# A change to a kernel

A Trainium2 kernel in raw Bass. Each change is traced through the code before it is run; then its result is given, and at the end why.

## The inputs

From the reference program:

~~~python
kernel_name = 'mk_xattn_ffn_d1_seqx_r2_e5b600'
~~~

The reference program's inputs, by name, type and shape:

~~~text
x: float32 [16, 224, 512]
ctx_768: float32 [16, 750, 384]
mask_BxS2_bk0: bool [16, 750]
L0_xattn_W_q: float32 [512, 512]
L0_xattn_W_k: float32 [384, 512]
L0_xattn_W_v: float32 [384, 512]
L0_xattn_W_o: float32 [512, 512]
L0_xattn_b_o: float32 [512]
L0_ffn_Wr: float32 [512, 8]
L0_ffn_W1: float32 [8, 512, 2048]
L0_ffn_W2: float32 [8, 2048, 512]
~~~

## The kernel

This version passes the check below. Parts that the changes do not touch are left out, as marked.

~~~python
from contextlib import ExitStack
import concourse.bass as bass
from concourse import mybir
F32 = mybir.dt.float32
F32R = mybir.dt.float32r
I32 = mybir.dt.int32
U32 = mybir.dt.uint32
U8 = mybir.dt.uint8
ALU = mybir.AluOpType
ACT = mybir.ActivationFunctionType
AX = mybir.AxisListType
B, S, D = 16, 224, 512
SK, DC = 750, 384
H, DH = 8, 64
E, F = 8, 2048
NTOK = B * S
CAP = 1120
R = 112
NT = NTOK // R
KC = 125
NKEY = 2 * KC
DCH, CCH = D // 128, DC // 128
# ... lines 23 to 28 left out
CAPT = (CAP + 127) // 128
BLK = 3
NBLK = CAPT // BLK
FCH = F // 128
ZCOLS = 128
NDUMP = CAPT * 128
def f32(ap):
    return ap.bitcast(F32)
def wait_unless_first(engine, sem, value):
    if not isinstance(value, int) or value > 0:
        engine.wait_ge(sem, value)
def held(engine, passed, sem, value):
    engine.wait_ge(sem, value)
    engine.sem_inc(passed, 1)
def preamble(nc, T, A):
    with ExitStack() as ctx:
# ... lines 45 to 47 left out
        sem = lambda n: ctx.enter_context(nc.semaphore(n))
        b_in, mask_in, cleared, ident_done = sem("b_in"), sem("mask_in"), sem("cleared"), sem("ident_done")
# ... lines 50 to 52 left out
        def _(sp):
# ... lines 54 to 59 left out
        def _(pool):
# ... lines 61 to 68 left out
        def _(dve):
# ... lines 70 to 82 left out
        def _(pe):
# ... lines 84 to 140 left out
def attention_short(nc, T, A):
    with ExitStack() as ctx:
        def sb(name, shape, dt=F32):
            return ctx.enter_context(nc.sbuf_tensor(name, shape, dt))
        def psum(name):
            return ctx.enter_context(nc.psum_tensor(name, [128, 512], F32))
        def sem(name):
            return ctx.enter_context(nc.semaphore(name))
# ... lines 149 to 151 left out
        xn2 = sb("xn2", [R, TP, D])
        xT = [sb(f"xT_{k}", [128, DCH, TP * R], F32R) for k in ("hi", "lo")]
        cT = [sb(f"cT_{k}", [128, CCH, TP * KC], F32R) for k in ("hi", "lo")]
        qz = [[sb(f"q{h}_{k}", [128, 2, TP * R], F32R) for k in ("hi", "lo")] for h in range(2)]
        kT = [sb(f"k_{k}", [128, 2, TP * KC], F32R) for k in ("hi", "lo")]
        v_sb = [sb(f"v_{k}", [KC, TP, HP, 192], F32R) for k in ("hi", "lo")]
        P = sb("probs", [R, 4, 2, NKEY])
        pT = [sb(f"pT_{k}", [KC, 2, 2 * S], F32R) for k in ("hi", "lo")]
        oT = [sb(f"oT_{k}", [128, HP, TP * R], F32R) for k in ("hi", "lo")]
# ... lines 161 to 180 left out
        passed = sem("passed")
# ... lines 182 to 202 left out
        def _(sp):
# ... lines 204 to 232 left out
        def _(pool):
# ... lines 234 to 240 left out
            def iteration(p, nxt):
# ... lines 242 to 244 left out
                for u in range(NU):
# ... lines 246 to 248 left out
                    nc.gpsimd.tensor_tensor(P[:, u % 4], P[:, u % 4], rsum[:, u % 4, :].unsqueeze(2).to_broadcast([R, 2, NKEY]),
                                            ALU.mult).then_inc(normed, 1)
# ... lines 251 to 263 left out
        def _(act):
            def split_hi(p, nxt, kind, i):
                act.wait_ge(proj_mm, ring(p, nxt, kind, i) + 1)
                src = bank(p, nxt, kind, i)
                if kind == "fx":
                    nc.scalar.activation(xT[0][:, i, :], src[:, 0:TP * R], ACT.Copy).then_inc(proj_hi, 1)
                elif kind == "fc":
                    nc.scalar.activation(cT[0][:, i, :], src[:, 0:TP * KC], ACT.Copy).then_inc(proj_hi, 1)
                elif kind == "v":
                    nc.scalar.activation(v_sb[0][:, i, :, 0:64], v_half(src, 0), ACT.Copy)
                    nc.scalar.activation(v_sb[0][:, i, :, 128:192], v_half(src, 1), ACT.Copy).then_inc(proj_hi, 1)
                elif kind == "q":
                    nc.scalar.activation(qz[0][0][0:64, i % 2, :], src[0:64, 0:TP * R], ACT.Copy)
                    nc.scalar.activation(qz[1][0][64:128, i % 2, :], src[64:128, 0:TP * R], ACT.Copy).then_inc(proj_hi, 1)
                else:
                    nc.scalar.activation(kT[0][:, i % 2, :], src[:, 0:TP * KC], ACT.Copy).then_inc(proj_hi, 1)
            def iteration(p, nxt):
                for kind, i in split_steps(nxt):
# ... lines 282 to 290 left out
                    elif kind == "t":
                        act.wait_ge(t_mm, NU * p + i + 1)
                        nc.scalar.activation(pT[0][:, i % 2, :], psT[i % 2][0:KC, 0:2 * S], ACT.Copy).then_inc(pt_hi, 1)
                    elif kind == "o" and i % 2:
                        j, hp, b = i // 2, i // 4, (i // 2) % 2
                        act.wait_ge(o_mm, NU // 2 * p + j + 1)
                        nc.scalar.activation(oT[0][:, hp, b * S:(b + 1) * S], psO[j % 2][:, 0:S], ACT.Copy).then_inc(o_hi, 1)
            def split_weight(name):
                at, n = PARTS[name]
                for c in range(at, at + n):
                    act.wait_ge(w_in[c % NS], 16 * (c // NS + 1))
                    nc.scalar.activation(T["w_hi"][:, c, :], ring_slots[c % NS], ACT.Copy).then_inc(w_hi, 1)
# ... lines 303 to 314 left out
        def _(dve):
            def split_lo(p, nxt, kind, i):
# ... lines 317 to 330 left out
                nc.vector.tensor_tensor(o, a, f32(h), ALU.subtract).then_inc(proj_done, 1)
# ... lines 332 to 349 left out
            def mask_bias(n):
                dve.wait_ge(m_in, 32 * n)
                nc.vector.tensor_scalar(mb[:], m_sb[:], 1.0, BIG, ALU.subtract, ALU.mult).then_inc(mbias, 1)
                dve.wait_ge(mbias, n)
            def tail_stats(p, nxt, t):
# ... lines 355 to 357 left out
                nc.vector.tensor_tensor(xr[:, t, :], bank(p, nxt, "wo", t)[0:R, :], xr[:, t, :], ALU.add).then_inc(proj_done, 1)
# ... lines 359 to 362 left out
            def tail_apply(p, t):
                dve.wait_ge(rs2_done, TP * p + t + 1)
                nc.vector.tensor_scalar(xn2[:, t, :], xr[:, t, :], mv2[:, t, 0:1], rs2[:, t:t + 1],
                                        ALU.subtract, ALU.mult).then_inc(xn2_done, 1)
            def iteration(p, nxt):
                for kind, i in steps(nxt):
# ... lines 369 to 388 left out
                    elif kind == "t":
                        dve.wait_ge(pt_hi, NU * p + i + 1)
                        nc.vector.tensor_tensor(pT[1][:, i % 2, :], psT[i % 2][0:KC, 0:2 * S], f32(pT[0][:, i % 2, :]),
                                                ALU.subtract).then_inc(pt_lo, 1)
                    elif kind == "o" and i % 2:
                        j, hp, b = i // 2, i // 4, (i // 2) % 2
                        dve.wait_ge(o_hi, NU // 2 * p + j + 1)
                        nc.vector.tensor_tensor(oT[1][:, hp, b * S:(b + 1) * S], psO[j % 2][:, 0:S],
                                                f32(oT[0][:, hp, b * S:(b + 1) * S]), ALU.subtract).then_inc(o_lo, 1)
# ... lines 398 to 423 left out
            def split_weight(name):
                at, n = PARTS[name]
                for c in range(at, at + n):
                    dve.wait_ge(w_hi, c + 1)
                    nc.vector.tensor_tensor(T["w_lo"][:, c, :], ring_slots[c % NS], f32(T["w_hi"][:, c, :]),
                                            ALU.subtract).then_inc(w_lo, 1)
# ... lines 430 to 439 left out
        def _(pe):
            ident = T["ident"]
            def product(out, stationary, moving, n, first=True, last=True):
                for c in range(n):
                    for j, (a, b) in enumerate(((0, 0), (0, 1), (1, 0))):
                        mm = nc.tensor.matmul(out, stationary(a, c), moving(b, c), start=first and c == 0 and j == 0,
                                              stop=last and c == n - 1 and j == 2, skip_group_check=True)
                return mm
# ... lines 448 to 547 left out
        for it in range(2):
            out += [("s", h, it), ("pT", h, it), ("o", h, it)]
    for it in range(2):
        out += [("oT", 0, it), ("wo", 0, it), ("x2T", 0, it), ("lg", 0, it)]
    return out
def attention_general(nc, T, A):
    with ExitStack() as ctx:
        def sb(name, shape, dt=F32):
            return ctx.enter_context(nc.sbuf_tensor(f"g_{name}", shape, dt))
        def sem(name):
            return ctx.enter_context(nc.semaphore(f"g_{name}"))
        NK, HALF = SK // KC, SK // 2
# ... lines 560 to 562 left out
        x_sb, xr, xn2, c_sb = sb("x", [R, 2, D]), sb("xr", [R, 2, D]), sb("xn2", [R, 2, D]), sb("c", [KC, NK, DC])
        m_sb, mb, P = sb("m", [R, SK], U8), sb("mask_bias", [R, SK]), sb("probs", [R, SK])
        xT, cT = sb("xT", [128, DCH, 2 * R]), sb("cT", [128, CCH, SK])
# ... lines 566 to 573 left out
        passed = sem("passed")
# ... lines 575 to 580 left out
        def _(sp):
# ... lines 582 to 586 left out
            with sp.Fori(0, B) as b:
# ... lines 588 to 593 left out
                sp.dma_start(m_sb[:], A["mask"][bass.ds(b, 1), :].partition_broadcast(R)).then_inc(m_in, 16)
# ... lines 595 to 597 left out
                sp.dma_start(rows(A["xn2"]), xn2[:]).then_inc(xn2_out, 16)
# ... lines 599 to 601 left out
        def _(pool):
            def rstd(n, cols, v, r):
                pool.wait_ge(var, n)
                nc.gpsimd.tensor_tensor(r, v, T["eps"][0:R, 0:cols], ALU.add).then_inc(eps, 1)
                pool.wait_ge(eps, n)
                nc.gpsimd.tensor_tensor(r, r, T["mhalf"][0:R, 0:cols], ALU.pow).then_inc(rs_done, 1)
# ... lines 608 to 612 left out
        def _(act):
# ... lines 614 to 618 left out
        def _(dve):
            dve.sem_inc(taken, 1)
            with dve.Fori(0, B) as b:
                done = [0]
                def then(ins):
                    done[0] += 1
                    ins.then_inc(step, 1)
                    held(dve, passed, step, GSTEPS * b + done[0])
# ... lines 627 to 634 left out
                for it in range(2):
                    nc.vector.tensor_scalar(x_sb[:, it, :], x_sb[:, it, :], mv[:, it, 0:1], rs[:, it:it + 1],
                                            ALU.subtract, ALU.mult).then_inc(xn_done, 1)
# ... lines 638 to 640 left out
                for n, (kind, i, it) in enumerate(ORDER):
# ... lines 642 to 676 left out
                    elif kind == "wo":
                        nc.vector.tensor_tensor(xr[:, it, :], ps[0][0:R, :], xr[:, it, :], ALU.add).then_inc(x2_done, 1)
# ... lines 679 to 682 left out
                        nc.vector.tensor_scalar(xn2[:, it, :], xr[:, it, :], mv[:, it, 0:1], rs[:, it:it + 1],
                                                ALU.subtract, ALU.mult).then_inc(xn2_done, 1)
# ... lines 685 to 693 left out
        def _(pe):
            ident = T["ident"]
            def product(out, stationary, moving, n):
                for c in range(n):
                    mm = nc.tensor.matmul(out, stationary(c), moving(c), start=c == 0, stop=c == n - 1)
                return mm
            pe.wait_ge(w_in, 64)
            with pe.Fori(0, B) as b:
                for n, (kind, i, it) in enumerate(ORDER):
                    pe.wait_ge(taken, 1 + TAKEN * b + sum(k != "wo" for k, _, _ in ORDER[:n]))
# ... lines 704 to 726 left out
                            mm = nc.tensor.matmul(ps[k][0:R, 0:HALF], qT[:, mine], kT[:, k * HALF:(k + 1) * HALF], start=True, stop=True)
                    elif kind == "pT":
                        for j in range(NK):
                            at = j % (NK // 2) * R
                            mm = nc.tensor.transpose(ps[j // (NK // 2)][0:KC, at:at + R], P[:, j * KC:(j + 1) * KC], ident[0:R, 0:R])
                    elif kind == "o":
                        mm = product(ps[0][0:R, 0:DH], lambda c: pT[:, c, :], lambda c: v_sb[:, c, i * DH:(i + 1) * DH], NK)
                    elif kind in ("oT", "x2T"):
                        src = o_sb if kind == "oT" else xn2
                        for c in range(DCH):
                            mm = nc.tensor.transpose(ps[0][:, c * R:(c + 1) * R], src[:, it, c * 128:(c + 1) * 128], ident[0:R, 0:R])
                    elif kind == "wo":
                        mm = product(ps[0][0:R, :], lambda c: oT[:, c, :], lambda c: wo[:, c, :], DCH)
                    else:
                        mm = product(ps[0][0:R, 0:E], lambda c: x2T[:, c, :], lambda c: T["wr"][:, c, :], DCH)
                    mm.then_inc(made, 1)
def over_experts(ap):
    return ap.rearrange("p e t -> p t e")
def each_expert(ap):
    return ap.unsqueeze(1).to_broadcast([R, E, NT])
def each_token(ap):
# ... lines 748 to 757 stand in the diff
BEFORE = 5
def piece(T, k, pair, j):
    if j < 2:
        return T["w1"][k][:, 2 * j:2 * j + 2, pair * 256:(pair + 1) * 256]
    return T["w2"][k][:, 2 * pair + j - 2, :]
def staged(T, pair, j):
    s = T["stage"][:, pair % 2, j, :]
    return s.rearrange("p (c f) -> p c f", c=2) if j < 2 else s
def load_pair(sp, T, A, e, pair):
    w = A["w1"][bass.ds(e, 1)].rearrange("o (c p) f -> p (o c) f", p=128)
    sp.dma_start(T["stage"][:, pair % 2, 0:2, :].rearrange("p j (c f) -> p (j c) f", c=2),
                 w[:, :, pair * 256:(pair + 1) * 256]).then_inc(T["w_in"][pair % 2], 16)
    w = A["w2"][bass.ds(e, 1)].rearrange("o (c p) n -> p (o c) n", p=128)
    sp.dma_start(T["stage"][:, pair % 2, 2:4, :], w[:, 2 * pair:2 * pair + 2, :]).then_inc(T["w_in"][pair % 2], 16)
def split_pair_hi(act, nc, T, e, pair, j):
    act.wait_ge(T["w_in"][pair % 2], 32 * (WPAIRS // 2 * e + pair // 2 + 1))
    nc.scalar.activation(piece(T, 0, pair, j), staged(T, pair, j), ACT.Copy).then_inc(T["w_hi_done"], 1)
def split_pair_lo(engine, T, e, pair, j):
    engine.wait_ge(T["w_hi_done"], PIECES * (WPAIRS * e + pair) + j + 1)
    engine.tensor_tensor(piece(T, 1, pair, j), staged(T, pair, j), f32(piece(T, 0, pair, j)), ALU.subtract).then_inc(T["w_lo_done"], 1)
def router(nc, T, A):
    with ExitStack() as ctx:
        def sb(name, shape, dt=F32):
            return ctx.enter_context(nc.sbuf_tensor(name, shape, dt))
        def sem(name):
            return ctx.enter_context(nc.semaphore(name))
# ... lines 784 to 786 left out
        iota_i, iota_t, dump_i = sb("iota_i", [R, 128], I32), sb("iota_t_i", [R, CAPT], I32), sb("dump_i", [128, CAPT], I32)
        red, cnt, over = sb("red", [R, 4, NT]), sb("cnt", [R, E]), sb("over", [1, 2])
        more = sb("more_f", [1, E, NBLK])
# ... lines 790 to 794 left out
        def _(sp):
            for pair in range(EARLY):
                load_pair(sp, T, A, 0, pair)
            sp.wait_ge(T["dump_cleared"], 16 * CAPT)
        @block.gpsimd
        def _(pool):
            nc.gpsimd.iota(rank_i[:], pattern=[[-1, E], [0, NT]], base=E, channel_multiplier=0).then_inc(iotas, 1)
            nc.gpsimd.iota(id_i[:], pattern=[[R, NT]], base=0, channel_multiplier=1).then_inc(iotas, 1)
            nc.gpsimd.iota(iota_i[:], pattern=[[1, 128]], base=0, channel_multiplier=0).then_inc(iotas, 1)
            nc.gpsimd.iota(iota_t[:], pattern=[[1, CAPT]], base=0, channel_multiplier=0).then_inc(iotas, 1)
            nc.gpsimd.iota(dump_i[:], pattern=[[128, CAPT]], base=NTOK, channel_multiplier=1).then_inc(iotas, 1)
            nc.gpsimd.memset(T["ones_m"][:], 1.0).then_inc(consts, 1)
            nc.gpsimd.memset(T["after"][:], 1.0).then_inc(consts, 1)
            nc.gpsimd.memset(T["not_first"][:], 1.0).then_inc(consts, 1)
# ... lines 809 to 811 left out
            nc.gpsimd.memset(T["not_first"][:, :, 0:1], 0.0).then_inc(consts, 1)
# ... lines 813 to 816 left out
        def _(dve):
            done = [0]
            def then(ins):
                done[0] += 1
                ins.then_inc(step, 1)
                dve.wait_ge(step, done[0])
# ... lines 823 to 825 left out
            nc.vector.tensor_copy(T["iota"][:], iota_i[:])
            nc.vector.tensor_copy(T["iota_t"][:], iota_t[:])
            nc.vector.tensor_copy(T["dump"][:], dump_i[:])
            nc.vector.tensor_copy(T["vals"][:, :, :, 0], each_expert(id_i[:]))
            nc.vector.memset(T["vals"][:, :, :, 3], 1.0)
            then(nc.vector.tensor_reduce(red[:, 0, :], over_experts(logits[:]), AX.X, ALU.max))
            nc.vector.tensor_tensor(z[:], logits[:], each_expert(red[:, 0, :]), ALU.subtract).then_inc(shifted, 1)
# ... lines 833 to 847 left out
            then(nc.vector.tensor_tensor(T["has"][:], sel[:, 0], sel[:, 1], ALU.add))
            then(nc.vector.tensor_tensor(T["gate"][:], probs[:], T["has"][:], ALU.mult))
            nc.vector.tensor_copy(T["gate_hi"][:], T["gate"][:])
            nc.vector.tensor_copy(T["keep"][:], T["has"][:])
            then(nc.vector.tensor_reduce(cnt[:], T["has"][:], AX.X, ALU.add))
            nc.vector.tensor_copy(T["vals"][:, :, :, 1], f32(T["gate_hi"][:]))
            nc.vector.tensor_tensor(T["vals"][:, :, :, 2], T["gate"][:], f32(T["gate_hi"][:]), ALU.subtract)
# ... lines 855 to 859 left out
            nc.vector.tensor_copy(T["more"][:], more[:].rearrange("p e k -> p (e k)"))
# ... lines 861 to 863 left out
        def _(act):
# ... lines 865 to 870 left out
        def _(pe):
# ... lines 872 to 874 left out
def threshold(nc, T):
    with ExitStack() as ctx:
        def sb(name, shape, dt=F32):
            return ctx.enter_context(nc.sbuf_tensor(name, shape, dt))
        def sem(name):
            return ctx.enter_context(nc.semaphore(name))
        low, cand, bit, add_i = sb("low", [R, E], I32), sb("cand", [R, E], I32), sb("bit", [R, E], I32), sb("add_i", [R, E], I32)
        take, cnt, quota = sb("take", [R, E]), sb("tcnt", [R, E]), sb("quota", [R, E])
        ge, above, tie, before = sb("ge", [R, E, NT]), sb("above", [R, E, NT]), sb("tie", [R, E, NT]), sb("before_t", [R, E, NT])
# ... lines 884 to 889 left out
        def _(dve):
            def then(ins, at):
                ins.then_inc(step, 1)
                dve.wait_ge(step, at)
            then(nc.vector.memset(low[:], 0), 1)
            then(nc.vector.memset(bit[:], 1 << (BITS - 1)), 2)
            with dve.Fori(0, BITS) as i:
                at = SETUP + PER * i
                then(nc.vector.tensor_tensor(cand[:], low[:], bit[:], ALU.bitwise_or), at + 1)
                then(nc.vector.tensor_tensor(ge[:], T["gate"][:], each_token(cand[:].bitcast(F32)), ALU.is_ge), at + 2)
                then(nc.vector.tensor_tensor(ge[:], ge[:], T["has"][:], ALU.mult), at + 3)
                nc.vector.tensor_reduce(cnt[:], ge[:], AX.X, ALU.add).then_inc(part, 1)
# ... lines 902 to 908 left out
            then(nc.vector.tensor_tensor(above[:], T["gate"][:], least, ALU.is_gt), n + 1)
            then(nc.vector.tensor_tensor(above[:], above[:], T["has"][:], ALU.mult), n + 2)
            then(nc.vector.tensor_tensor(tie[:], T["gate"][:], least, ALU.is_equal), n + 3)
            then(nc.vector.tensor_tensor(tie[:], tie[:], T["has"][:], ALU.mult), n + 4)
            nc.vector.tensor_reduce(cnt[:], above[:], AX.X, ALU.add).then_inc(part, 1)
            dve.wait_ge(counted, BITS + 1)
            then(nc.vector.tensor_scalar(quota[:], ps[0:R, 0:E], -1.0, float(CAP), ALU.mult, ALU.add), n + 5)
            then(nc.vector.tensor_tensor_scan(flat(before[:]), flat(T["not_first"][:]), flat(tie[:]), 0.0, ALU.mult, ALU.add), n + 6)
            nc.vector.tensor_tensor(before[:], before[:], tie[:], ALU.subtract).then_inc(part, 1)
            dve.wait_ge(ranked, 1)
            then(nc.vector.tensor_tensor(ge[:], ps[0:R, 0:E * NT].rearrange("p (e t) -> p e t", e=E), each_token(quota[:]), ALU.is_lt), n + 7)
            then(nc.vector.tensor_tensor(tie[:], tie[:], ge[:], ALU.mult), n + 8)
            then(nc.vector.tensor_tensor(T["keep"][:], above[:], tie[:], ALU.add), n + 9)
        @block.tensor
        def _(pe):
            with pe.Fori(0, BITS + 1) as i:
                pe.wait_ge(part, i + 1)
                nc.tensor.matmul(ps[0:R, 0:E], T["ones_m"][:], cnt[:], start=True, stop=True).then_inc(counted, 1)
            pe.wait_ge(part, BITS + 2)
            nc.tensor.matmul(ps[0:R, 0:E * NT], T["after"][:], flat(tie[:]), start=True, stop=False)
            nc.tensor.matmul(ps[0:R, 0:E * NT], T["ones_m"][:], flat(before[:]), start=False, stop=True).then_inc(ranked, 1)
        @block.gpsimd
        def _(pool):
            pool.wait_ge(step, SETUP + PER * BITS + 9)
        @block.scalar
        def _(act):
            act.wait_ge(step, SETUP + PER * BITS + 9)
        @block.sync
# ... lines 937 to 942 stand in the diff
    with ExitStack() as ctx:
        def sb(name, shape, dt=F32):
            return ctx.enter_context(nc.sbuf_tensor(name, shape, dt))
        def psum(name):
            return ctx.enter_context(nc.psum_tensor(name, [128, 512], F32))
# ... lines 948 to 1127 stand in the diff
            nc.vector.tensor_tensor(before[:], before[:], T["keep"][:], ALU.subtract).then_inc(marks, 1)
            for bank in (*psH, psY[BLK - 1]):
                s = nc.vector.memset(bank[:], 0.0)
            s.then_inc(cleared, 1)
            dve.wait_ge(placed, 1)
            pos = psI[0:R, 0:E * NT].rearrange("p (e t) -> p e t", e=E)
            nc.vector.tensor_copy(pos_i[:, 0], pos).then_inc(prep, 1)
            dve.wait_ge(prep, 2)
            nc.vector.tensor_scalar(pos_i[:, 1], pos_i[:, 0], 7, None, ALU.logical_shift_right).then_inc(prep, 1)
            dve.wait_ge(prep, 3)
            nc.vector.tensor_copy(T["slot_tile"][:], pos_i[:, 1])
            nc.vector.tensor_scalar(pos_i[:, 0], pos_i[:, 0], 127, None, ALU.bitwise_and).then_inc(prep, 1)
            dve.wait_ge(prep, 4)
            nc.vector.tensor_copy(before[:], pos_i[:, 0]).then_inc(prep, 1)
            dve.wait_ge(prep, 5)
            nc.vector.scalar_tensor_tensor(out=flat(before[:]), in0=flat(before[:]), scalar=1.0, in1=flat(T["keep"][:]),
                                           op0=ALU.add, op1=ALU.mult).then_inc(prep, 1)
# ... lines 1145 to 1163 stand in the diff
                for c in chunks:
                    for j, (a, b) in enumerate(((0, 0), (0, 1), (1, 0))):
# ... lines 1166 to 1175 stand in the diff
                    m = tile_rows(k, t)
# ... lines 1177 to 1245 stand in the diff
        "ident": sb("ident", [128, 128]), "ones": sb("ones", [128, 1]), "mhalf": sb("mhalf", [128, TP]), "eps": sb("eps", [128, TP]),
        "minus_one": sb("minus_one", [128, 2]),
        "flag": sb("flag", [1, 1], I32), "logits": sb("logits", [R, E, NT]),
# ... lines 1249 to 1258 stand in the diff
    }
def expert_weights(nc, T, ctx):
    T["w1"] = [ctx.enter_context(nc.sbuf_tensor(f"w1_{k}", [128, DCH, F], F32R)) for k in ("hi", "lo")]
    T["w2"] = [ctx.enter_context(nc.sbuf_tensor(f"w2_{k}", [128, FCH, D], F32R)) for k in ("hi", "lo")]
    T["stage"] = ctx.enter_context(nc.sbuf_tensor("stage", [128, 2, PIECES, 512], F32))
    T["w_in"] = [ctx.enter_context(nc.semaphore(f"w_in{i}")) for i in range(2)]
    T["w_hi_done"], T["w_lo_done"] = (ctx.enter_context(nc.semaphore(f"w_split_{k}")) for k in ("hi", "lo"))
def flag_value(nc, T):
    return nc.values_load(T["flag"][0:1, 0:1], min_val=0, max_val=1, skip_runtime_bounds_check_because="it is a comparison's result")
def build(nc, x, ctx, mask, wq, wk, wv, wo, bo, wr, w1, w2, out):
    A = dict(x=x.rearrange("b s d -> (b s) d"), ctx=ctx, mask=mask.bitcast(U8).rearrange("(b k) -> b k", b=B), wq=wq, wk=wk, wv=wv, wo=wo,
             bo=bo, wr=wr, w1=w1, w2=w2, out=out)
    A["xn2"] = nc.dram_tensor("xn2_rows", [NTOK, D], F32, kind="Internal").ap()
    with ExitStack() as stack:
        T = persistent(nc, stack)
        T["dump_cleared"] = stack.enter_context(nc.semaphore("dump_cleared"))
        with ExitStack() as att:
            sb = lambda name, shape, dt=F32: att.enter_context(nc.sbuf_tensor(name, shape, dt))
            T["w_hi"], T["w_lo"] = sb("w_hi", [128, WCH, D], F32R), sb("w_lo", [128, WCH, D], F32R)
            T["bias"], T["wr"] = sb("bias", [R, D]), sb("wr", [128, DCH, E])
            T["zrow"] = sb("zrow", [128, ZCOLS])
# ... lines 1280 to 1311 left out
~~~

## The check

Each version is built for the chip and then run in the instruction-level simulator with its race detector on. The run must end, and the outputs must be finite and agree with the reference within bounds. A version can fail by a data race, a semaphore race, a deadlock, NaN or inf, wrong values, a read of memory that it has not written, or a refusal by the build. The simulator fills memory that was never written with NaN and refuses most reads of bytes that still belong to an earlier tile.

## Change 1, to the kernel above

~~~diff
--- before.py
+++ after.py
@@ -748,10 +748,8 @@
     return ap.unsqueeze(2).to_broadcast([R, E, NT])
 def flat(ap):
     return ap.rearrange("p e t -> p (e t)")
-STEPS = NBLK * FCH
 PIECES = 4
 WPAIRS = FCH // 2
-QUART = NT // 4
 EARLY = 2
 EARLY_LO = 1
 POOL_PAIRS = 4
@@ -937,6 +935,11 @@
         def _(sp):
             sp.wait_ge(step, SETUP + PER * BITS + 9)
 TILES = ((0, 1, 8), (2, 3, 7), (4, 5, 6))
+NBLOCKS = E * NBLK
+GROUP = 4
+GROUPS = NT // GROUP
+SLOT_STEPS = 5
+TURN_AT = 8
 def tile_rows(k, t):
     return min(128, CAP - TILES[k][t] * 128)
 def experts(nc, T, A):
@@ -948,180 +951,159 @@
         def sem(name):
             return ctx.enter_context(nc.semaphore(name))
         w1, w2 = T["w1"], T["w2"]
-        xg, xT = sb("xg", [128, BLK, D]), [sb(f"xgT_{k}", [128, DCH, BLK * 128], F32R) for k in ("hi", "lo")]
+        xg, ys = T["xg"], T["ys"]
+        xT = [[sb(f"xgT{i}_{k}", [128, DCH, BLK * 128], F32R) for k in ("hi", "lo")] for i in range(2)]
         hT = [sb(f"hT_{k}", [128, 2, BLK * 128], F32R) for k in ("hi", "lo")]
-        ys = sb("ys", [128, BLK, D])
-        onehot, moves = sb("onehot", [R, 2, QUART, 128], F32R), sb("moves", [R, NT, CAPT, 4], F32R)
-        eq_t, before, pos_i = sb("eq_t", [R, NT, CAPT]), sb("before", [R, E, NT]), sb("pos_i", [R, 2, E, NT], I32)
+        onehot, moves = sb("onehot", [R, 2, GROUP, 128], F32R), sb("moves", [R, NT, CAPT, 4], F32R)
+        eq_t = sb("eq_t", [R, NT, CAPT])
+        before, pos_i = T["before"], T["pos_i"]
         slot, gsum = sb("slot", [128, CAPT, 4]), sb("gsum", [128, 3, CAPT])
-        gid = [sb(f"gid_{k}", [128, CAPT], I32) for k in ("next", "now")]
-        sid = [sb(f"sid_{k}", [128, CAPT], I32) for k in ("next", "now")]
-        gate = [sb(f"slot_gate_{k}", [128, CAPT]) for k in ("next", "now")]
+        gid = [sb(f"gid{i}", [128, CAPT], I32) for i in range(2)]
+        sid = [sb(f"sid{i}", [128, CAPT], I32) for i in range(2)]
+        gate = [sb(f"slot_gate{i}", [128, CAPT]) for i in range(2)]
         psY, psH, psX, psI = [psum(f"psY{i}") for i in range(BLK)], [psum("psH0"), psum("psH1")], [psum("psX0"), psum("psX1")], psum("psI")
         gathered, scattered = sem("gathered"), sem("scattered")
         x_mm, x_hi, x_lo = sem("x_mm"), sem("x_hi"), sem("x_lo")
         h_mm, h_hi, h_lo = sem("h_mm"), sem("h_hi"), sem("h_lo")
         y_mm, y_done = sem("y_mm"), sem("y_done")
         marks, placed, prep = sem("marks"), sem("placed"), sem("prep")
-        moves_done, onehot_done, slot_mm, slot_step, slots_next, slots_now = (
-            sem("moves_done"), sem("onehot_done"), sem("slot_mm"), sem("slot_step"), sem("slots_next"), sem("slots_now"))
-        eq_done, passed, cleared = sem("eq_done"), sem("passed"), sem("y_cleared")
-        SLOT_STEPS = 5
+        eq_done, moves_done, onehot_done, slot_mm, slot_step, slots_ready = (
+            sem("eq_done"), sem("moves_done"), sem("onehot_done"), sem("slot_mm"), sem("slot_step"), sem("slots_ready"))
+        cleared = sem("y_cleared")
         block = ctx.enter_context(nc.Block())
         def cols(k):
             return sum(tile_rows(k, t) for t in range(BLK))
-        def refresh(e, k, f):
-            if isinstance(e, int) and e == 0 and k == 0:
-                return (BEFORE + f // 2, 2 * (f % 2)) if f < 2 * (WPAIRS - BEFORE) else None
-            if k == NBLK - 1 and f >= 2:
-                return (f - 2) // 2, 2 * (f % 2)
+        def refresh(n, f):
+            e, k = divmod(n, NBLK)
+            if n == 0:
+                return (0, BEFORE + f // 2, 2 * (f % 2)) if f < 2 * (WPAIRS - BEFORE) else None
+            if k == NBLK - 1 and f >= 2 and e + 1 < E:
+                return e + 1, (f - 2) // 2, 2 * (f % 2)
             if k == 0 and f < 2:
-                return WPAIRS - 1, 2 * f
+                return e, WPAIRS - 1, 2 * f
             return None
+        def turned(n, f):
+            return f - TURN_AT if n + 1 < NBLOCKS and 0 <= f - TURN_AT < DCH else None
         @block.sync
         def _(sp):
-            def load(e, pair):
-                sp.wait_ge(T["w_lo_done"], PIECES * (WPAIRS * e + pair - 1))
-                load_pair(sp, T, A, e, pair)
-            for pair in range(EARLY, WPAIRS):
-                load(0, pair)
-            with sp.Fori(1, E) as e:
-                for pair in range(WPAIRS):
-                    load(e, pair)
+            for e in range(E):
+                for pair in range(EARLY if e == 0 else 0, WPAIRS):
+                    sp.wait_ge(T["w_lo_done"], PIECES * (WPAIRS * e + pair - 1))
+                    load_pair(sp, T, A, e, pair)
             sp.wait_ge(scattered, 16 * CAPT * E)
         @block.gpsimd
         def _(pool):
-            def gather(k, ids, sem, value):
-                held(pool, passed, sem, value)
+            def gather(n):
+                e, k = divmod(n, NBLK)
+                if k == 0:
+                    pool.wait_ge(slots_ready, e + 1)
+                if n:
+                    pool.wait_ge(x_mm, DCH * n)
                 for t in range(BLK):
-                    n = tile_rows(k, t)
-                    c = TILES[k][t]
+                    m, c = tile_rows(k, t), TILES[k][t]
                     nc.gpsimd.indirect_dma_start(
-                        out=xg[0:n, t, :], out_offset=None, in_=A["xn2"],
-                        in_offset=bass.IndirectOffsetOnAxis(ap=ids[0:n, c:c + 1].bitcast(U32), axis=0)).then_inc(gathered, 16)
-            def scatter(e, k):
-                held(pool, passed, y_done, CAPT * e + BLK * (k + 1))
+                        out=xg[0:m, t, :], out_offset=None, in_=A["xn2"],
+                        in_offset=bass.IndirectOffsetOnAxis(ap=gid[e % 2][0:m, c:c + 1].bitcast(U32), axis=0)).then_inc(gathered, 16)
+            def scatter(n):
+                e, k = divmod(n, NBLK)
                 for t in range(BLK):
-                    n = tile_rows(k, t)
-                    c = TILES[k][t]
+                    m, c = tile_rows(k, t), TILES[k][t]
+                    pool.wait_ge(y_done, BLK * n + t + 1)
                     nc.gpsimd.indirect_dma_start(
-                        out=A["out"], out_offset=bass.IndirectOffsetOnAxis(ap=sid[1][0:n, c:c + 1].bitcast(U32), axis=0),
-                        in_=ys[0:n, t, :], in_offset=None, compute_op=ALU.add).then_inc(scattered, 16)
-            def expert(e, nxt):
-                pool.wait_ge(slots_now, e + 1)
-                gather(1, gid[1], x_mm, DCH * (NBLK * e + 1))
-                gather(2, gid[1], x_mm, DCH * (NBLK * e + 2))
-                scatter(e, 0)
-                if nxt:
-                    pool.wait_ge(slots_next, e + 2)
-                    gather(0, gid[0], x_mm, DCH * (NBLK * e + 3))
-                scatter(e, 1)
-                scatter(e, 2)
+                        out=A["out"], out_offset=bass.IndirectOffsetOnAxis(ap=sid[e % 2][0:m, c:c + 1].bitcast(U32), axis=0),
+                        in_=ys[0:m, t, :], in_offset=None, compute_op=ALU.add).then_inc(scattered, 16)
             for pair in range(EARLY_LO, POOL_PAIRS):
                 for j in range(PIECES):
                     split_pair_lo(nc.gpsimd, T, 0, pair, j)
-            gather(0, gid[0], slots_next, 1)
-            expert(0, True)
-            with pool.Fori(1, E - 1) as e:
-                expert(e, True)
-            expert(E - 1, False)
+            gather(0)
+            gather(1)
+            for n in range(NBLOCKS):
+                if n + 2 < NBLOCKS:
+                    gather(n + 2)
+                scatter(n)
         @block.scalar
         def _(act):
-            def split_x(n, k):
-                for c in range(DCH):
-                    act.wait_ge(x_mm, DCH * n + c + 1)
-                    nc.scalar.activation(xT[0][:, c, 0:cols(k)], psX[c % 2][:, 0:cols(k)], ACT.Copy).then_inc(x_hi, 1)
-            def expert(e, nxt):
-                for k in range(NBLK):
-                    for f in range(FCH):
-                        act.wait_ge(h_mm, STEPS * e + FCH * k + f + 1)
-                        nc.scalar.activation(hT[0][:, f % 2, 0:cols(k)], psH[f % 2][:, 0:cols(k)], ACT.Relu).then_inc(h_hi, 1)
-                        r = refresh(e, k, f)
-                        if r and (k == 0 or nxt):
-                            wait_unless_first(act, y_mm, STEPS * e if k == 0 else STEPS * e + FCH * k + 2 * r[0] + 2)
-                            for j in (r[1], r[1] + 1):
-                                split_pair_hi(act, nc, T, e if k == 0 else e + 1, r[0], j)
-                    if k < NBLK - 1 or nxt:
-                        split_x(NBLK * e + k + 1, (k + 1) % NBLK)
+            def split_x(n, c):
+                m = cols(n % NBLK)
+                act.wait_ge(x_mm, DCH * n + c + 1)
+                nc.scalar.activation(xT[n % 2][0][:, c, 0:m], psX[c % 2][:, 0:m], ACT.Copy).then_inc(x_hi, 1)
             for pair in range(EARLY, BEFORE):
                 for j in range(PIECES):
                     split_pair_hi(act, nc, T, 0, pair, j)
-            split_x(0, 0)
-            expert(0, True)
-            with act.Fori(1, E - 1) as e:
-                expert(e, True)
-            expert(E - 1, False)
+            for c in range(DCH):
+                split_x(0, c)
+            for n in range(NBLOCKS):
+                m = cols(n % NBLK)
+                for f in range(FCH):
+                    act.wait_ge(h_mm, FCH * n + f + 1)
+                    nc.scalar.activation(hT[0][:, f % 2, 0:m], psH[f % 2][:, 0:m], ACT.Relu).then_inc(h_hi, 1)
+                    c = turned(n, f)
+                    if c is not None:
+                        split_x(n + 1, c)
+                    r = refresh(n, f)
+                    if r:
+                        if n and r[2]:
+                            act.wait_ge(y_mm, FCH * n + f - 1)
+                        for j in (r[2], r[2] + 1):
+                            split_pair_hi(act, nc, T, r[0], r[1], j)
         @block.vector
         def _(dve):
-            def split_x(n, k):
-                for c in range(DCH):
-                    dve.wait_ge(x_hi, DCH * n + c + 1)
-                    nc.vector.tensor_tensor(xT[1][:, c, 0:cols(k)], psX[c % 2][:, 0:cols(k)], f32(xT[0][:, c, 0:cols(k)]),
-                                            ALU.subtract).then_inc(x_lo, 1)
+            def split_x(n, c):
+                m = cols(n % NBLK)
+                dve.wait_ge(x_hi, DCH * n + c + 1)
+                nc.vector.tensor_tensor(xT[n % 2][1][:, c, 0:m], psX[c % 2][:, 0:m], f32(xT[n % 2][0][:, c, 0:m]),
+                                        ALU.subtract).then_inc(x_lo, 1)
+            def slot_tiles(e):
+                if e:
+                    dve.wait_ge(moves_done, e)
+                nc.vector.tensor_tensor(eq_t[:], T["iota_t"][:].unsqueeze(1).to_broadcast([R, NT, CAPT]),
+                                        T["slot_tile"][:, e, :].unsqueeze(2).to_broadcast([R, NT, CAPT]),
+                                        ALU.is_equal).then_inc(eq_done, 1)
             def slot_moves(e):
-                nc.vector.tensor_tensor(eq_t[:], T["iota_t"][:].unsqueeze(1).to_broadcast([R, NT, CAPT]),
-                                        T["slot_tile"][:, bass.ds(e, 1), :].rearrange("p o t -> p (o t)").unsqueeze(2)
-                                        .to_broadcast([R, NT, CAPT]), ALU.is_equal).then_inc(eq_done, 1)
                 dve.wait_ge(eq_done, e + 1)
+                if e:
+                    dve.wait_ge(slot_mm, GROUPS * e)
                 nc.vector.tensor_tensor(moves[:], eq_t[:].unsqueeze(3).to_broadcast([R, NT, CAPT, 4]),
-                                        T["vals"][:, bass.ds(e, 1), :, :].rearrange("p o t v -> p (o t) v").unsqueeze(2)
-                                        .to_broadcast([R, NT, CAPT, 4]), ALU.mult).then_inc(moves_done, 1)
+                                        T["vals"][:, e, :, :].unsqueeze(2).to_broadcast([R, NT, CAPT, 4]),
+                                        ALU.mult).then_inc(moves_done, 1)
             def slot_onehot(e, q):
-                if q >= 2:
-                    dve.wait_ge(slot_mm, 4 * e + q - 1)
-                nc.vector.tensor_tensor(onehot[:, q % 2], T["iota"][:].unsqueeze(1).to_broadcast([R, QUART, 128]),
-                                        T["slot_row"][:, bass.ds(e, 1), q * QUART:(q + 1) * QUART]
-                                        .rearrange("p o t -> p (o t)").unsqueeze(2).to_broadcast([R, QUART, 128]),
+                if GROUPS * e + q >= 2:
+                    dve.wait_ge(slot_mm, GROUPS * e + q - 1)
+                nc.vector.tensor_tensor(onehot[:, q % 2], T["iota"][:].unsqueeze(1).to_broadcast([R, GROUP, 128]),
+                                        T["slot_row"][:, e, q * GROUP:(q + 1) * GROUP].unsqueeze(2).to_broadcast([R, GROUP, 128]),
                                         ALU.is_equal).then_inc(onehot_done, 1)
             def slot_ids(e):
                 def then(ins, at):
                     ins.then_inc(slot_step, 1)
                     dve.wait_ge(slot_step, SLOT_STEPS * e + at)
-                dve.wait_ge(slot_mm, 4 * e + 4)
+                dve.wait_ge(slot_mm, GROUPS * (e + 1))
+                if e >= 2:
+                    dve.wait_ge(scattered, 16 * CAPT * (e - 1))
                 then(nc.vector.tensor_copy(slot[:], psI[:, 0:CAPT * 4].rearrange("p (a v) -> p a v", v=4)), 1)
-                nc.vector.tensor_copy(gid[0][:], slot[:, :, 0])
-                nc.vector.tensor_tensor(gate[0][:], slot[:, :, 1], slot[:, :, 2], ALU.add)
+                nc.vector.tensor_copy(gid[e % 2][:], slot[:, :, 0])
+                nc.vector.tensor_tensor(gate[e % 2][:], slot[:, :, 1], slot[:, :, 2], ALU.add)
                 then(nc.vector.tensor_tensor(gsum[:, 0, :], slot[:, :, 3], T["dump"][:], ALU.mult), 2)
                 then(nc.vector.tensor_tensor(gsum[:, 1, :], T["dump"][:], gsum[:, 0, :], ALU.subtract), 3)
                 then(nc.vector.tensor_tensor(gsum[:, 2, :], gsum[:, 1, :], slot[:, :, 0], ALU.add), 4)
-                then(nc.vector.tensor_copy(sid[0][:], gsum[:, 2, :]), 5)
-                nc.vector.tensor_copy(slot[:, :, 0], slot[:, :, 3]).then_inc(slots_next, 1)
-            def slots_take_over(e):
-                dve.wait_ge(slots_next, e + 1)
-                wait_unless_first(dve, scattered, 16 * CAPT * e)
-                nc.vector.tensor_copy(gid[1][:], gid[0][:])
-                nc.vector.tensor_copy(sid[1][:], sid[0][:])
-                nc.vector.tensor_copy(gate[1][:], gate[0][:]).then_inc(slots_now, 1)
-            def y_out(e, k):
-                dve.wait_ge(y_mm, STEPS * e + FCH * (k + 1))
-                dve.wait_ge(slots_now, e + 1)
-                wait_unless_first(dve, scattered, 16 * (CAPT * e + BLK * k))
+                then(nc.vector.tensor_copy(sid[e % 2][:], gsum[:, 2, :]), 5)
+                nc.vector.tensor_copy(slot[:, :, 0], slot[:, :, 3]).then_inc(slots_ready, 1)
+            def y_out(n):
+                e, k = divmod(n, NBLK)
+                dve.wait_ge(y_mm, FCH * (n + 1))
                 for t in range(BLK):
-                    n, c = tile_rows(k, t), TILES[k][t]
-                    nc.vector.tensor_scalar(ys[0:n, t, :], psY[t][0:n, :], gate[1][0:n, c:c + 1], None, ALU.mult).then_inc(y_done, 1)
-            def expert(e, nxt):
-                for k in range(NBLK):
-                    for f in range(FCH):
-                        n = cols(k)
-                        dve.wait_ge(h_hi, STEPS * e + FCH * k + f + 1)
-                        nc.vector.scalar_tensor_tensor(out=hT[1][:, f % 2, 0:n], in0=psH[f % 2][:, 0:n], scalar=0.0,
-                                                       in1=f32(hT[0][:, f % 2, 0:n]), op0=ALU.max, op1=ALU.subtract).then_inc(h_lo, 1)
-                        r = refresh(e, k, f)
-                        if r and (k == 0 or nxt):
-                            for j in (r[1], r[1] + 1):
-                                split_pair_lo(nc.vector, T, e if k == 0 else e + 1, r[0], j)
-                        if k == 0 and f == 8:
-                            slots_take_over(e)
-                        if k == 1 and nxt:
-                            if f == 1:
-                                slot_moves(e + 1)
-                            if f in (3, 5, 7, 9):
-                                slot_onehot(e + 1, (f - 3) // 2)
-                            if f == 12:
-                                slot_ids(e + 1)
-                    if k < NBLK - 1 or nxt:
-                        split_x(NBLK * e + k + 1, (k + 1) % NBLK)
-                    y_out(e, k)
+                    m, c = tile_rows(k, t), TILES[k][t]
+                    if n:
+                        dve.wait_ge(scattered, 16 * (BLK * (n - 1) + t + 1))
+                    nc.vector.tensor_scalar(ys[0:m, t, :], psY[t][0:m, :], gate[e % 2][0:m, c:c + 1], None, ALU.mult).then_inc(y_done, 1)
+            def next_slots(e, f):
+                if f == 1:
+                    slot_tiles(e)
+                if f == 2:
+                    slot_moves(e)
+                if 3 <= f < 3 + GROUPS:
+                    slot_onehot(e, f - 3)
+                if f == 3 + GROUPS + 2:
+                    slot_ids(e)
             nc.vector.tensor_tensor_scan(flat(before[:]), flat(T["not_first"][:]), flat(T["keep"][:]), 0.0,
                                          ALU.mult, ALU.add).then_inc(prep, 1)
             dve.wait_ge(prep, 1)
@@ -1145,19 +1127,36 @@
             dve.wait_ge(prep, 6)
             nc.vector.tensor_scalar(T["slot_row"][:], before[:], -1.0, None, ALU.add).then_inc(prep, 1)
             dve.wait_ge(prep, 7)
+            slot_tiles(0)
             slot_moves(0)
-            for q in range(4):
+            for q in range(GROUPS):
                 slot_onehot(0, q)
             slot_ids(0)
             dve.wait_ge(T["w_lo_done"], PIECES * POOL_PAIRS)
             for pair in range(POOL_PAIRS, BEFORE):
                 for j in range(PIECES):
                     split_pair_lo(nc.vector, T, 0, pair, j)
-            split_x(0, 0)
-            expert(0, True)
-            with dve.Fori(1, E - 1) as e:
-                expert(e, True)
-            expert(E - 1, False)
+            for c in range(DCH):
+                split_x(0, c)
+            for n in range(NBLOCKS):
+                e, k = divmod(n, NBLK)
+                for f in range(FCH):
+                    m = cols(k)
+                    dve.wait_ge(h_hi, FCH * n + f + 1)
+                    nc.vector.scalar_tensor_tensor(out=hT[1][:, f % 2, 0:m], in0=psH[f % 2][:, 0:m], scalar=0.0,
+                                                   in1=f32(hT[0][:, f % 2, 0:m]), op0=ALU.max, op1=ALU.subtract).then_inc(h_lo, 1)
+                    if f == 0 and n:
+                        y_out(n - 1)
+                    c = turned(n, f)
+                    if c is not None:
+                        split_x(n + 1, c)
+                    r = refresh(n, f)
+                    if r:
+                        for j in (r[2], r[2] + 1):
+                            split_pair_lo(nc.vector, T, r[0], r[1], j)
+                    if k == 1 and e + 1 < E:
+                        next_slots(e + 1, f)
+            y_out(NBLOCKS - 1)
         @block.tensor
         def _(pe):
             def product(out, stationary, moving, chunks, first, last):
@@ -1166,10 +1165,11 @@
                         mm = nc.tensor.matmul(out, stationary(a, c), moving(b, c), start=first and c == chunks[0] and j == 0,
                                               stop=last and c == chunks[-1] and j == 2, skip_group_check=True)
                 return mm
-            def turn(n, k, c):
+            def turn(n, c):
+                k = n % NBLK
                 if c == 0:
                     pe.wait_ge(gathered, 16 * BLK * (n + 1))
-                if c >= 2:
+                if DCH * n + c >= 2:
                     pe.wait_ge(x_lo, DCH * n + c - 1)
                 at = 0
                 for t in range(BLK):
@@ -1177,69 +1177,67 @@
                     mm = nc.tensor.transpose(psX[c % 2][:, at:at + m], xg[0:m, t, c * 128:(c + 1) * 128], T["ident"][0:m, 0:m])
                     at += m
                 mm.then_inc(x_mm, 1)
-            def hidden(e, k, f, n):
+            def hidden(n, f, tiles):
+                e, k = divmod(n, NBLK)
+                m = cols(k) if tiles == BLK else tiles * 128
                 if f == 0:
-                    pe.wait_ge(x_lo, DCH * (NBLK * e + k + 1))
+                    pe.wait_ge(x_lo, DCH * (n + 1))
                 if k == 0 and f % 2 == 0:
                     pe.wait_ge(T["w_lo_done"], PIECES * (WPAIRS * e + f // 2 + 1))
-                if f >= 2 or k > 0:
-                    pe.wait_ge(h_lo, STEPS * e + FCH * k + f - 1)
-                product(psH[f % 2][:, 0:n], lambda a, c: w1[a][:, c, f * 128:(f + 1) * 128], lambda b, c: xT[b][:, c, 0:n],
+                if FCH * n + f >= 2:
+                    pe.wait_ge(h_lo, FCH * n + f - 1)
+                product(psH[f % 2][:, 0:m], lambda a, c: w1[a][:, c, f * 128:(f + 1) * 128], lambda b, c: xT[n % 2][b][:, c, 0:m],
                         range(DCH), True, True).then_inc(h_mm, 1)
-            def output(e, k, f, tiles):
-                pe.wait_ge(h_lo, STEPS * e + FCH * k + f + 1)
-                if f == 0:
-                    wait_unless_first(pe, y_done, CAPT * e + BLK * k)
+            def output(n, f, tiles):
+                pe.wait_ge(h_lo, FCH * n + f + 1)
                 for t in range(tiles):
-                    m = tile_rows(k, t)
+                    m = tile_rows(n % NBLK, t)
+                    if f == 0 and n:
+                        pe.wait_ge(y_done, BLK * (n - 1) + t + 1)
                     mm = product(psY[t][0:m, :], lambda a, c: hT[a][:, f % 2, t * 128:t * 128 + m], lambda b, c: w2[b][:, f, :],
                                  range(1), f == 0, f == FCH - 1)
                 mm.then_inc(y_mm, 1)
             def slot_product(e, q):
-                pe.wait_ge(onehot_done, 4 * e + q + 1)
+                pe.wait_ge(onehot_done, GROUPS * e + q + 1)
                 if q == 0:
                     pe.wait_ge(moves_done, e + 1)
-                for t in range(QUART):
+                for t in range(GROUP):
                     mm = nc.tensor.matmul(psI[:, 0:CAPT * 4], onehot[:, q % 2, t, :],
-                                          moves[:, q * QUART + t].rearrange("p a v -> p (a v)"),
-                                          start=q == 0 and t == 0, stop=q == 3 and t == QUART - 1, skip_group_check=True)
+                                          moves[:, q * GROUP + t].rearrange("p a v -> p (a v)"),
+                                          start=q == 0 and t == 0, stop=q == GROUPS - 1 and t == GROUP - 1, skip_group_check=True)
                 mm.then_inc(slot_mm, 1)
-            def expert_block(e, k, nxt, tiles):
-                more = k < NBLK - 1 or nxt
-                n, k2 = NBLK * e + k + 1, (k + 1) % NBLK
-                for f in range(FCH):
-                    hidden(e, k, f, cols(k) if tiles == BLK else tiles * 128)
-                    if f == FCH - 1 and more:
-                        turn(n, k2, 0)
-                        turn(n, k2, 1)
-                    if f:
-                        output(e, k, f - 1, tiles)
-                    if k == 1 and nxt and f in (4, 6, 8, 10):
-                        slot_product(e + 1, (f - 4) // 2)
-                if more:
-                    turn(n, k2, 2)
-                    turn(n, k2, 3)
-                output(e, k, FCH - 1, tiles)
-            def expert(e, nxt):
-                for k in range(NBLK):
-                    full = nc.values_load(T["more"][0:1, bass.ds(e * NBLK + k, 1)], engines=(mybir.EngineType.PE,), min_val=0,
-                                          max_val=1, skip_runtime_bounds_check_because="it is a comparison's result")
-                    with pe.If(full == 1):
-                        expert_block(e, k, nxt, BLK)
-                    with pe.Else():
-                        expert_block(e, k, nxt, BLK - 1)
+            def steps_from_one(n, tiles):
+                e, k = divmod(n, NBLK)
+                for f in range(1, FCH):
+                    hidden(n, f, tiles)
+                    c = turned(n, f)
+                    if c is not None:
+                        turn(n + 1, c)
+                    if k == 1 and e + 1 < E and 4 <= f < 4 + GROUPS:
+                        slot_product(e + 1, f - 4)
+                    output(n, f - 1, tiles)
+            def more(n):
+                return nc.values_load(T["more"][0:1, n:n + 1], engines=(mybir.EngineType.PE,), min_val=0,
+                                      max_val=1, skip_runtime_bounds_check_because="it is a comparison's result")
             pe.wait_ge(marks, 1)
             nc.tensor.matmul(psI[0:R, 0:E * NT], T["after"][:], flat(T["keep"][:]), start=True, stop=False)
             nc.tensor.matmul(psI[0:R, 0:E * NT], T["ones_m"][:], flat(before[:]), start=False, stop=True).then_inc(placed, 1)
-            for q in range(4):
+            for q in range(GROUPS):
                 slot_product(0, q)
             for c in range(DCH):
-                turn(0, 0, c)
+                turn(0, c)
             pe.wait_ge(cleared, 1)
-            expert(0, True)
-            with pe.Fori(1, E - 1) as e:
-                expert(e, True)
-            expert(E - 1, False)
+            hidden(0, 0, BLK)
+            full = more(0)
+            for n in range(NBLOCKS):
+                with pe.If(full == 1):
+                    steps_from_one(n, BLK)
+                with pe.Else():
+                    steps_from_one(n, BLK - 1)
+                if n + 1 < NBLOCKS:
+                    hidden(n + 1, 0, BLK)
+                    full = more(n + 1)
+                output(n, FCH - 1, BLK)
 def persistent(nc, ctx):
     sb = lambda name, shape, dt=F32: ctx.enter_context(nc.sbuf_tensor(name, shape, dt))
     return {
@@ -1249,10 +1247,13 @@
     }
 def routing(nc, ctx):
     sb = lambda name, shape, dt=F32: ctx.enter_context(nc.sbuf_tensor(name, shape, dt))
+    xg, ys = sb("xg", [128, BLK, D]), sb("ys", [128, BLK, D])
+    table = lambda of, i: of[0:R, i // 2, i % 2 * E * NT:(i % 2 + 1) * E * NT].rearrange("p (e t) -> p e t", e=E)
     return {
-        "gate": sb("gate", [R, E, NT]), "has": sb("has", [R, E, NT]), "keep": sb("keep", [R, E, NT]),
-        "gate_hi": sb("gate_hi", [R, E, NT], F32R), "vals": sb("vals", [R, E, NT, 4]),
-        "slot_tile": sb("slot_tile", [R, E, NT]), "slot_row": sb("slot_row", [R, E, NT]), "not_first": sb("not_first", [R, E, NT]),
+        "xg": xg, "ys": ys,
+        "gate": table(xg, 0), "has": table(xg, 1), "keep": table(xg, 2), "not_first": table(xg, 3), "before": table(xg, 4),
+        "gate_hi": table(ys, 0).bitcast(F32R), "pos_i": ys[0:R, 1, :].bitcast(I32).rearrange("p (k e t) -> p k e t", k=2, e=E),
+        "vals": sb("vals", [R, E, NT, 4]), "slot_tile": sb("slot_tile", [R, E, NT]), "slot_row": sb("slot_row", [R, E, NT]),
         "ones_m": sb("ones_m", [R, R]), "after": sb("after", [R, R]), "iota": sb("iota", [R, 128]),
         "iota_t": sb("iota_t", [R, CAPT]), "dump": sb("dump", [128, CAPT]),
         "more": sb("more", [1, E * NBLK], I32),
~~~

### Trace

1. The diff, in order.
- Constants: STEPS and QUART go; NBLOCKS=24, GROUP=4, GROUPS=32/4=8 and TURN_AT=8 arrive.
- `xg` and `ys` come from `routing`; `xT` is doubled, `gid`/`sid`/`gate` alternate by expert, and `onehot` shrinks to 4 tiles.
- `refresh` takes a flat block n, and the SP load loop is unrolled.
- Pool: gathers run two blocks ahead, and each scatter tile waits on its own `y_done`.
- ACT: `split_x` at f=8..11, new `y_mm` waits.
- DVE: `y_out(n-1)` at f=0 of block n, with per-tile `scattered` waits; slot work at k=1.
- PE: step 0 of the next block is hoisted out of the If, and the last output always uses BLK tiles.
- `routing`: gate, has, keep, not_first and before lie in `xg`; gate_hi and pos_i lie in `ys`.

2. Shapes and space. E*NT=256, so `table(xg, i)` puts two tables in each 512-column row; i=0..4 uses rows 0 to 2 without overlap. pos_i needs 2*256=512 words, exactly `ys[0:R, 1, :]`, and gate_hi is in row 0. Per partition in `experts`, the second xT pair adds 2*4*384*4=12288 B. The seven tables removed free 5*1024+1024+2048=8192 B, and onehot falls from 8192 to 4096 B. These changes cancel.

3. Can gather 0 overwrite a live table in `xg`? It waits `slots_ready` 1, incremented at the end of `slot_ids(0)`. DVE passes `placed` (PE's reads of keep and before) and prep 7 before that, and `slot_ids(0)` waits `slot_mm` 8. Later DVE work uses slot_tile, slot_row and vals, which keep their own tensors. pos_i and gate_hi in `ys` are used by DVE well before `y_out(0)`. This closes.

4. Gather reuse of `xg`. gather(1) waits x_mm 4, all transposes of block 0; gather(2) waits 8. `turn(n, 0)` waits `gathered` 48*(n+1). The next gather cannot be issued until that turn has finished, so this is a count of everything in flight. gather(3) also waits slots_ready 2, reached at block 1, f=13; scatter(0) is already issued in loop trip 0. No cycle appears.

5. Weights. At block 2, f=3, pair 0, w2 chunks 0 and 1 are replaced; ACT waits y_mm 32+2=34, meaning outputs 0 and 1 are done. At f=15, pair 6, it waits 32+14, covering outputs 12 and 13. At f=2 the w1 columns belong to hidden 0 and 1, and h_mm 32+3 covers them. At block 3, f=1, w2 chunks 14 and 15 wait y_mm 48, the last output of block 2. For block 0, f=0..5 gives pairs 5, 6, 7, in the order of the counts. Closed.

6. xT, hT, psX. Block n+1 writes `xT[(n+1)%2]` at f=8, after h_mm 16n+9, so hidden(n-1,15) is finished. `turn` waits x_lo 4n+c-1; for c=0 that is 4n-1, the split of c=2 one block earlier in the same bank. hidden(n+1,0) precedes output(n,15), but hT slot 0 was last read by output(n,14), issued earlier still; MATMULs complete in order.

7. Slot work. At e=1: tiles f=1, moves f=2, onehot q at f=3+q, product q at PE f=4+q. onehot q=2 at f=5 waits slot_mm 8+1, the product at f=4. `slot_ids` at f=13 waits 16, the product at f=11. psI is overwritten only after `onehot_done`, which DVE raises after its earlier psI read. These counts close.

8. Is `output(n, 15, BLK)` harmful when steps used two tiles? Tile 2 then adds with start=False onto an old psY[2]. That bank was zeroed by the memset under `cleared` and stays finite, and hT columns 256 on come from a zeroed or older psH. Empty slots have gate 0, so the product stays 0. The y_done wait for t=2 is skipped, but the write needs h_lo 16n+16, which DVE raises after y_out(n-1) in its FIFO. The result stays finite.

9. Now the scatters. New code: `dve.wait_ge(scattered, 16 * (BLK * (n - 1) + t + 1))`, then ys tile t is overwritten. Pool issues each tile after `pool.wait_ge(y_done, BLK * n + t + 1)` and never waits for the previous scatter. y_out(0) has no `scattered` wait, so y_done 1, 2, 3 can all be raised and three DMAs of block 0 be in flight, each adding 16 to one semaphore. At y_out(1), t=0, the wait is for 16. Can increments of tiles 1 and 2 meet it? The Trainium skill's DMA page says engines finish independently and that two DMAs in flight on one semaphore can fill an earlier one's count. So 16 need not mean tile 0 landed. The removed wait, `16 * (CAPT * e + BLK * k)`, counted every scatter issued so far, and the removed `held(... y_done ...)` issued a block's scatters together; neither ambiguity existed there.

10. Consequences. ys tile 0 can be rewritten while scatter 0 still reads it. Also, block 3 tile 0 (expert 1) may be scattered while block 2 tiles 1 and 2 (expert 0) are in flight: y_out(3), t=0 asks only for 16*7, while block 2 ends at 16*9. A token routed to experts 0 and 1 can be in both, and the skill's DMA page says an accumulating DMA beside another access of the same bytes loses an addition. So out has a possible unordered read-modify-write too.

11. Could queue order rescue it? All scatters issue from GpSimd, but the skill states that DMAs through the same engine and queue are not ordered. A simulator that completes them in order would let this through; the printed lines do not settle that.

12. Weighing. Aliasing, weights and pipeline counts close. The open fault is first met at y_out(1), block 2, f=0: a wait of 16 with up to 48 increments outstanding. The ambiguous wait precedes the possible conflicts on ys and out, so the forecast is a semaphore race, with a data race next.

Verdict before the run: it fails with a semaphore race (chance of passing: 35 in 100).

### Result

The version failed with a semaphore race.

~~~text
SemaphoreRace: DVE (I-8159) waits for semaphore $186 scattered >= 16, which can be met by Pool (I-5926) (incremented it to 16) and also by Pool (I-5934) (incremented it to 48): on hardware the wait may pass after either.
~~~

## Trying a fix

Step 9 found it: in `y_out(1)`, t=0, DVE waits for `scattered` 16, while block 0's three scatters can raise semaphore $186 from 0 to 48. One wait for block n-1's whole total, before the tile loop, removes that ambiguity and orders the `out` additions of step 10.

~~~diff
--- before.py
+++ after.py
@@ -1091,8 +1091,8 @@
                 e, k = divmod(n, NBLK)
                 dve.wait_ge(y_mm, FCH * (n + 1))
+                if n:
+                    dve.wait_ge(scattered, 16 * BLK * n)
                 for t in range(BLK):
                     m, c = tile_rows(k, t), TILES[k][t]
-                    if n:
-                        dve.wait_ge(scattered, 16 * (BLK * (n - 1) + t + 1))
                     nc.vector.tensor_scalar(ys[0:m, t, :], psY[t][0:m, :], gate[e % 2][0:m, c:c + 1], None, ALU.mult).then_inc(y_done, 1)
             def next_slots(e, f):
~~~

Block n's first scatter needs `y_done` 3n+1, raised after the wait for 48n, so no later increment can fill that count. The wait in `slot_ids` for 144(e-1) repeats the total already seen by `y_out(3(e-1))` and is also safe. Pool can issue scatter(n-1) before `y_out(n)` needs it, so no cycle appears. Space is unchanged. The remaining risk is a fault hidden behind this one, in the aliased tables or the two-tile branch. Chance of passing: 85 in 100.

The patched version passed the check.

The run confirms that the count in `y_out` was the reported fault and that no other fails this check; the patched version was not run on a chip. The patch cures it, and scatters are still issued tile by tile. It gives up one overlap: a tile of `ys` can no longer be rewritten while scatters of later tiles of the previous block are in flight. The order on `out` was not tested alone.

## Why change 1 failed

The rule that decides the case is on the Trainium skill's DMA page: the engines finish independently, so with several DMAs in flight on one semaphore, a count below their total does not say which of them has landed.

Before the change, `wait_unless_first(dve, scattered, 16 * (CAPT * e + BLK * k))` asked for every scatter issued so far, and the next scatters needed `y_done` increments that came after it.

By that page a chip could be harmed: the `tensor_scalar` may rewrite a tile of `ys` that its scatter is still reading.

The trace in hindsight. The forecast was right. Step 9 decided it, and it holds.

Step 11's doubt is settled: the check does not credit queue order between these scatters. Step 10's second fault, scatters of experts 0 and 1 overlapping on `out`, is not reported by the message. The patched version lacks it, because `y_out(3)` there waits 16*9=144 before raising the `y_done` that block 3's scatters need. Steps 2 to 8 found no fault, and the patched version, which keeps that code, passed.

To carry over. When a wait for a whole batch of DMAs is split into per-transfer waits on the same semaphore, compare each waited value with every increment that can arrive before the wait passes. An increment that the value does not count is safe only if it is ordered after the wait or after the increments that the wait counted; otherwise the value does not identify one DMA.
